# A change to a kernel

A Trainium2 kernel in raw Bass. Each change is traced through the code before it is run; then its result is given, and at the end why.

## The inputs

From the reference program:

~~~python
kernel_name = 'mk_metaformer_d1_conv_nchw256_r2_1e14a9'
~~~

The reference program's inputs, by name, type and shape:

~~~text
x: float32 [32, 128, 56, 56]
L0_conv_w: float32 [128, 128, 3, 3]
L0_conv_b: float32 [128]
L0_conv_gamma: float32 [128]
L0_conv_beta: float32 [128]
L0_ffn_attention_mask: float32 [8, 1, 1, 2048]
L0_ffn_wr: float32 [128, 1]
L0_ffn_br: float32 [1]
L0_ffn_w1: float32 [128, 512]
L0_ffn_b1: float32 [512]
L0_ffn_w2: float32 [512, 128]
L0_ffn_b2: float32 [128]
~~~

## The kernel

This version passes the check below. Parts that the changes do not touch are left out, as marked.

~~~python
import numpy as np
import concourse.bass as bass
from concourse import mybir
from contextlib import ExitStack
C = 128
SIDE = 56
TOK = SIDE * SIDE
ROWS = 8
T = ROWS * SIDE
NCH = TOK // T
TAPS = 9
PAD = SIDE + 2
TILE = 112
NT = TOK // TILE
TPG = T // TILE
HID = 512
NB = HID // C
TOP = max(1, int(0.5 * TOK)) - 1
HALF = (NCH + 1) // 2
CAND = 16
SUB = C // CAND
SLEN = TOK // SUB
# ... lines 23 to 28 stand in the diff
    t = np.zeros((C, K_END), np.float32)
    p, q = np.arange(C)[:, None], np.arange(C)[None, :]
    t[:, K_ID:K_ID + C] = p == q
    t[:, K_CEN:K_CEN + C] = (p == q) - 1.0 / C
    t[:, K_CAND:K_CAND + CAND - 1] = p % CAND == q[:, 1:CAND]
    t[:, K_STRI:K_STRI + C] = p < q
    t[:, K_TRIU:K_TRIU + MR_COLS] = p <= q[:, :MR_COLS]
    t[:, K_ONES:K_ONES + C] = 1.0
    t[:, K_CIDX] = np.arange(C) % CAND
    t[:, K_MHALF:K_END] = -0.5
    return t
POS = 2 * NB * NCH
# ... lines 41 to 45 left out
BASE_AT = [34, 42, 52, 58, 65, 73, 79]
ROUTER_AT = [15, 16, 17, 20, 21, 23, 27]
COUNT_AT = [35, 39, 42, 46, 50, 53, 58, 61]
# ... lines 49 to 57 stand in the diff
    bf16, f16, i32 = mybir.dt.bfloat16, mybir.dt.float16, mybir.dt.int32
    ALU = mybir.AluOpType
    ACT = mybir.ActivationFunctionType
    AX = mybir.AxisListType
    x_v = x_in.rearrange("b c h w -> (b c) (h w)")
    out_v = out.rearrange("b c h w -> (b c) (h w)")
    y_dram = nc.dram_tensor("y_int", [n_img * C, TOK], f16).ap()
    w_dram = nc.dram_tensor("w_row", [n_img, TOK], f32).ap()
    with ExitStack() as ctx:
        def sb(name, shape, dt):
            return ctx.enter_context(nc.sbuf_tensor(name, shape, dt))
        def sem(name):
            return ctx.enter_context(nc.semaphore(name))
# ... lines 71 to 89 stand in the diff
        steps = sb("steps", [C, ROUNDS], f32)
        candc = sb("candc", [C, ROUNDS], f32)
        neg_b = sb("neg_b", [C, 1], f32)
        cand0 = sb("cand0", [C, 1], f32)
        alpha = sb("alpha", [C, 1], f32)
        bn_s = sb("bn_s", [C, 1], f32)
        bn_t = sb("bn_t", [C, 1], f32)
        xb = [sb(f"xb{b}", [C, TOK], f32) for b in range(2)]
# ... lines 98 to 131 stand in the diff
        cnt_c = sb("cnt_c", [C, 1], f16)
        cand_sel = sb("cand_sel", [C, CAND - 1], f16)
        reached = sb("reached", [C, CAND - 1], f32)
        ps = ctx.enter_context(nc.psum_tensor("ps", [C, 8, 512], f32))
        H_BANK, Y_BANK, T_BANK, BC0, BC1 = 0, 4, 5, 6, 7
        CEN_BANK, CONV_BANK = 0, 2
        ties_sb = mk[:, 2, :]
        cnt_ps = ps[:, T_BANK, 0:CAND - 1]
        off_ps = ps[0:MR_ROWS, T_BANK, T:T + 1]
        cw_loaded = sem("cw_loaded")
        kt_loaded = sem("kt_loaded")
        x0_begun = sem("x0_begun")
# ... lines 144 to 151 stand in the diff
        abs_summed = sem("abs_summed")
        cw_signed = sem("cw_signed")
        cw_transposed = sem("cw_transposed")
# ... lines 155 to 175 left out
        var_ready = sem("var_ready")
# ... lines 177 to 180 left out
        rms_ready = sem("rms_ready")
        norm_rows_in = sem("norm_rows_in")
        bc_stats = sem("bc_stats")
        u_ready = sem("u_ready")
        t_ready = sem("t_ready")
        base_ready = sem("base_ready")
# ... lines 187 to 189 left out
        w_taken = sem("w_taken")
# ... lines 191 to 195 left out
        search_step = sem("search_step")
# ... lines 197 to 199 left out
        ties_copied = sem("ties_copied")
        ties_scanned = sem("ties_scanned")
        gate_ready = sem("gate_ready")
# ... lines 203 to 211 stand in the diff
        out_ready = sem("out_ready")
        out_saved = [sem(f"out_saved{b}") for b in range(2)]
        def wait_count(eng, semaphore, value):
            if not (isinstance(value, int) and value <= 0):
                eng.wait_ge(semaphore, value)
        def pairs(eng, body, first, last, lo, hi):
            for n in range(lo, first):
                body(n, n % 2)
            turns = (last - first) // 2
            with eng.Fori(0, turns) as k:
                body(k * 2 + first, first % 2)
                body(k * 2 + (first + 1), (first + 1) % 2)
            for n in range(first + 2 * turns, hi):
                body(n, n % 2)
        def is_int(n):
            return isinstance(n, int)
        def has(n, low=0, high=n_img):
            return not is_int(n) or low <= n < high
        def cut(t, c, size=T):
            return t[:, c * size:(c + 1) * size]
        LOW_PART_AT = [p + 1 for p in NORM_AT]
        def due(table, shift, n, b, pos):
            steps = [table] if is_int(table) else table
            found = []
            for at, m, mb in ((pos, n + shift, (b + shift) % 2), (pos + POS, n + shift - 1, (b + shift + 1) % 2)):
                if at in steps and has(m):
                    found.append((m, mb, steps.index(at)))
            return found
        def done(table, shift, n, pos):
            steps = [table] if is_int(table) else table
# ... lines 242 to 260 stand in the diff
        block = ctx.enter_context(nc.Block())
        @block.sync
        def _(sp):
            sp.dma_start(cw, cw_in.rearrange("o i h w -> o (i h w)")).then_inc(cw_loaded, 16)
            sp.dma_start(xb[0][:, 0:HALF * T], x_v[0:C, 0:HALF * T]).then_inc(x0_begun, 16)
# ... lines 266 to 272 stand in the diff
            sp.dma_start(br_c, br_in.rearrange("(a n) -> a n", a=1).to_broadcast([C, 1])).then_inc(params_in, 16)
            for j in range(NB):
                sp.dma_start(b1c[:, j:j + 1], b1_in[j * C:(j + 1) * C].rearrange("(c a) -> c a", a=1)
                             ).then_inc(params_in, 16)
            def load_x(n, b, part):
                sp.dma_start(xb[b][:, PART[part]], x_v[bass.ds(n * C, C), PART[part]]).then_inc(xy_in[b][part], 16)
            def load_y(n, b, part):
                sp.dma_start(y16[b][:, PART[part]], y_dram[bass.ds(n * C, C), PART[part]]
                             ).then_inc(xy_in[b][part], 16)
            def phase1(n, b):
                sp.wait_ge(split_ready, (n + 1) * NCH)
                if has(n + 2):
                    sp.dma_start(xb[b][:, :], x_v[bass.ds((n + 2) * C, C), :]).then_inc(x_in_s[b], 16)
                else:
                    for part in range(2):
                        load_x(n + 2 - n_img, b, part)
                sp.wait_ge(y_copied, (n + 1) * NCH)
                sp.dma_start(y_dram[bass.ds(n * C, C), :], y16[b][:, :]).then_inc(y_saved[b], 16)
            pairs(sp, phase1, 1, n_img - 2, 0, n_img)
            for b in range(2):
                sp.wait_ge(y_saved[b], 16 * (n_img // 2))
                sp.wait_ge(bn_taken, (n_img - 1 + b) * NCH)
                for part in range(2):
                    load_y(b, b, part)
            def store(n, b, part):
                sp.wait_ge(out_ready, n * NCH + (HALF, NCH)[part])
                sp.dma_start(out_v[bass.ds(n * C, C), PART[part]], yo[b][:, PART[part]]).then_inc(out_saved[b], 16)
            def phase2(n, b):
                if has(n + 2, 2):
                    sp.wait_ge(base_ready, n * NCH + HALF)
                    load_x(n + 2, b, 0)
# ... lines 304 to 320 stand in the diff
                                 wrow[:, :]).then_inc(w_saved, 16)
                    sp.wait_ge(w_saved, (n + 1) * 16)
                    w_n = w_dram[bass.ds(n, 1), :]
                    sp.dma_start(wse[:, :], w_n.rearrange("a (s t) -> s a t", s=SUB).to_broadcast([SUB, CAND, SLEN])
                                 ).then_inc(w_search_in, 16)
                    sp.dma_start(wk[:, :], w_n.rearrange("a (r t) -> (a r) t", t=MR_COLS)).then_inc(w_mask_in, 16)
                if has(n + 2, 2):
                    sp.wait_ge(base_ready, (n + 1) * NCH)
                    load_x(n + 2, b, 1)
                    load_y(n + 2, b, 1)
                if has(n - 1):
                    store(n - 1, 1 - b, 0)
                    store(n - 1, 1 - b, 1)
            pairs(sp, phase2, *P2, -2, n_img + 1)
            for b in range(2):
                sp.wait_ge(out_saved[b], 32 * (n_img // 2))
        @block.gpsimd
# ... lines 338 to 360 stand in the diff
                                                ALU.pow).then_inc(rstd_ready, 1)
                    for m, mb, c in due(RELU_AT, 2, n, b, pos):
                        residual(m, mb, c)
                    for m, mb, c in due(LOW_PART_AT, 1, n, b, pos):
                        if has(m - 1):
# ... lines 366 to 371 stand in the diff
            act.dma_start(kt[:, :], consts).then_inc(kt_loaded, 16)
            act.wait_ge(cw_centred, 1)
            nc.scalar.activation(cwa, cwc, ACT.Abs, accum_out=abs_sum).then_inc(abs_summed, 1)
            nc.scalar.activation(cws, cwc.rearrange("o (i t) -> o t i", t=TAPS),
                                 ACT.Sign).then_inc(cw_signed, 1)
            for t in range(TAPS):
                act.wait_ge(cw_transposed, t + 1)
                nc.scalar.activation(cwT[:, t, :], ps[:, t % 2, 0:C // 2].bitcast(bf16),
                                     ACT.Copy).then_inc(cw_ready, 1)
            def sign(n, b, c):
# ... lines 382 to 388 left out
                bank = CEN_BANK + (b + c) % 2
# ... lines 390 to 394 left out
            def phase1(n, b):
                for c in range(NCH):
                    act.wait_ge(conv_done, n * NCH + c + 1)
                    if c == 0 and has(n - 2):
                        act.wait_ge(y_saved[b], (n - b) * 8)
                        act.wait_ge(bn_taken, (n - 1) * NCH)
                    nc.scalar.activation(cut(y16[b], c), ps[:, CONV_BANK + (b + c) % 2, 0:T],
                                         ACT.Copy).then_inc(y_copied, 1)
                    if has(n + 1):
                        sign(n + 1, 1 - b, c)
            pairs(act, phase1, 3, n_img - 1, 0, n_img)
            act.wait_ge(coef_ready, 2)
            def phase2(n, b):
                for pos in range(POS):
                    slot, j = divmod(pos, 2 * NB)
                    if j < NB and has(n):
                        g = n * NCH + slot
# ... lines 412 to 425 stand in the diff
                        act.wait_ge(y_done, m * NCH + c + 1)
                        if c == 0 and has(m - 2):
                            act.wait_ge(out_saved[mb], (m - mb) * 16)
                        nc.scalar.activation(cut(yo[mb], c), ps[:, Y_BANK, 0:T], ACT.Identity,
                                             bias=b2_c).then_inc(y_taken, 1)
                    for m, mb, c in due(RELU_AT, 2, n, b, pos):
# ... lines 432 to 434 left out
                        nc.scalar.activation(zr[(mb + c) % 2][:, :], cut(y16[mb], c), ACT.Relu,
                                             bias=bn_t[:, :], scale=bn_s[:, :]).then_inc(relu_ready, 1)
                    for m, mb, c in due(LOW_PART_AT, 1, n, b, pos):
                        if has(m - 1):
                            act.wait_ge(h_done, ((m - 1) * NCH + c + 1) * NB)
                            act.wait_ge(w_done, m)
                        act.wait_ge(t_ready, m * NCH + c + 1)
                        nc.scalar.activation(cut(th, c), tr[(mb + c) % 2][:, :], ACT.Copy).then_inc(th_ready, 1)
            pairs(act, phase2, *P2, -2, n_img + 1)
        @block.vector
        def _(dve):
            done = [0]
            def link(ins):
                done[0] += 1
                ins.then_inc(prep, 1)
                dve.wait_ge(prep, done[0])
# ... lines 451 to 453 left out
            V.tensor_copy(centre_r[:, :], kt[:, K_CEN:K_CEN + C]).then_inc(tables_ready, 1)
            def split(n, b, c):
# ... lines 456 to 462 left out
                V.tensor_copy(xh[(b + c) % 2][:, :], cut(xb[b], c)).then_inc(xh_ready, 1)
            def split_low(n, b, c):
                dve.wait_ge(xh_ready, n * NCH + c + 1)
                V.tensor_tensor(xl[(b + c) % 2][:, :], cut(xb[b], c), xh[(b + c) % 2][:, :].bitcast(f32),
                                ALU.subtract).then_inc(split_ready, 1)
# ... lines 468 to 472 left out
            for t in range(TAPS):
                last = V.tensor_scalar(cwc3[:, :, t], cw3[:, :, t], wmean[:, t:t + 1], -1.0, ALU.subtract, ALU.max)
# ... lines 475 to 479 left out
            def batch_stats(n, b, c):
                g = n * NCH + c
                dve.wait_ge(y_copied, g + 1)
                V.bn_stats(bnst[:, bass.ds(g, 1), :], cut(y16[b], c)).then_inc(bn_taken, 1)
            def phase1(n, b):
                for c in range(NCH):
                    if has(n + 1):
                        split(n + 1, 1 - b, c)
                        split_low(n + 1, 1 - b, c)
                    if c:
                        batch_stats(n, b, c - 1)
                    elif has(n - 1):
# ... lines 492 to 509 stand in the diff
            dve.wait_ge(abs_summed, 1)
            link(V.tensor_scalar(alpha[:, :], abs_sum, 1.0 / (C * TAPS), None, ALU.mult))
            link(V.scalar_tensor_tensor(mean_y, bn_mv[:, 0:1], alpha[:, :], cb_c, ALU.mult, ALU.add))
            link(V.tensor_scalar(bn_ve, bn_mv[:, 1:2], alpha[:, :], alpha[:, :], ALU.mult, ALU.mult))
            V.tensor_scalar(bn_ve, bn_ve, EPS, None, ALU.add).then_inc(var_bn_ready, 1)
            link(V.tensor_tensor(bias_d, cb_c, mean_y, ALU.subtract))
            dve.wait_ge(bn_rooted, 1)
# ... lines 517 to 540 stand in the diff
                dve.wait_ge(stat_step, m * STAT_STEPS + j)
            def token_variance(m):
                dve.wait_ge(stats_taken, (m + 1) * NCH)
                V.tensor_tensor(mean2, st[:, :, 1], st[:, :, 4], ALU.add)
                link_stat(V.tensor_tensor(dif, st[:, :, 1], st[:, :, 4], ALU.subtract), m, 1)
# ... lines 546 to 552 stand in the diff
            def split_stats(m):
# ... lines 554 to 561 stand in the diff
                dve.wait_ge(bc_stats, 2 * g + 1)
                V.tensor_tensor(ur[ring][:, :], cut(xb[b], c), ps[:, BC0, 0:T], ALU.mult).then_inc(u_ready, 1)
            def centre_tokens(m, b, c):
                g = m * NCH + c
                ring = (b + c) % 2
                dve.wait_ge(bc_stats, 2 * g + 2)
                dve.wait_ge(u_ready, g + 1)
                wait_count(dve, th_ready, g - 1)
                wait_count(dve, tl_ready, g - 1)
                V.tensor_tensor(tr[ring][:, :], ur[ring][:, :], ps[:, BC1, 0:T], ALU.subtract).then_inc(t_ready, 1)
            def token_base(m, b, c):
# ... lines 573 to 585 stand in the diff
                    dve.wait_ge(w_search_in, (n + 1) * 16)
                else:
                    dve.wait_ge(search_step, n * SEARCH_STEPS + 3 * r)
                with nc.allow_low_precision(reason="integers up to SLEN"):
                    V.tensor_scalar(junk[:, :], wse[:, :], cand0[:, :] if r == 0 else cand_c, None, ALU.is_ge,
                                    ALU.add, accum_out=cnt_c[:, :]).then_inc(part_counts, 1)
            def choose(n, r):
                dve.wait_ge(counts_summed, n * ROUNDS + r + 1)
                V.tensor_scalar(reached[:, :], cnt_ps, float(TOP), None, ALU.is_ge, ALU.add,
# ... lines 595 to 606 stand in the diff
                ins.then_inc(mask_step, 1)
                dve.wait_ge(mask_step, n * MASK_STEPS + j)
            def find_ties(n):
                dve.wait_ge(w_mask_in, (n + 1) * 16)
                V.tensor_scalar(at_least, wk[:, :], lo_c[R, :], 0.0, ALU.subtract, ALU.is_ge)
                link_mask(V.tensor_scalar(above, wk[:, :], lo_c[R, :], steps[R, ROUNDS - 1:ROUNDS],
                                          ALU.subtract, ALU.is_ge), n, 1)
                link_mask(V.tensor_tensor(ties, at_least, above, ALU.subtract), n, 2)
                V.tensor_reduce(rowg_c[R, :], above, AX.X, ALU.add)
                V.tensor_reduce(rowe_c[R, :], ties, AX.X, ALU.add).then_inc(ties_ready, 1)
            def copy_ties(n):
                dve.wait_ge(ties_t, n + 1)
                V.tensor_copy(et[:, :], ps[0:MR_COLS, T_BANK, 0:MR_ROWS])
                V.tensor_copy(off_c[R, :], off_ps).then_inc(ties_copied, 1)
            def gates(n):
                dve.wait_ge(ties_scanned, n + 1)
                dve.wait_ge(ties_copied, n + 1)
                link_mask(V.tensor_scalar(keep, ps[R, T_BANK, C:C + MR_COLS], off_c[R, :], float(TOP),
                                          ALU.add, ALU.is_le), n, 3)
                link_mask(V.tensor_tensor(keep, keep, ties, ALU.mult), n, 4)
# ... lines 627 to 643 stand in the diff
                    rounds = due(COUNT_AT, 0, *at)
                    for m, mb, r in rounds:
                        choose(m, r)
                    for m, mb, _ in due(COUNT_AT[0] - 1, 0, *at):
                        count_above(m, 0)
                    for m, mb, _ in due(MASK_AT, 0, *at):
# ... lines 650 to 656 stand in the diff
                        scale_tokens(m, mb, c)
                    for m, mb, r in rounds:
                        raise_end(m, r)
                    for m, mb, c in due([p + 1 for p in NORM_AT], 1, *at):
                        centre_tokens(m, mb, c)
                    for m, mb, _ in due(STAT_AT - 1, 1, *at):
                        mean_over_std(m)
                    for m, mb, c in due(OUT_AT, -1, *at):
# ... lines 665 to 667 left out
                    for m, mb, _ in due(ROUTER_AT[-1] + 1, 0, *at):
                        take_router(m)
                    for m, mb, _ in due(VAR_AT, 1, *at):
# ... lines 671 to 678 stand in the diff
                        if r + 1 < ROUNDS:
                            count_above(m, r + 1)
                        else:
                            find_ties(m)
            pairs(dve, phase2, *P2, -1, n_img + 1)
        @block.tensor
        def _(pe):
            M = nc.tensor.matmul
# ... lines 687 to 693 left out
            def centre(n, b, c):
# ... lines 695 to 697 left out
                bank = ps[:, CEN_BANK + (b + c) % 2, 0:T]
                M(bank, centre_r[:, :], xh[(b + c) % 2][:, :], start=True, stop=False)
                M(bank, centre_r[:, :], xl[(b + c) % 2][:, :], start=False, stop=True).then_inc(centred, 1)
            def conv(n, b, c):
# ... lines 702 to 704 left out
                bank = ps[:, CONV_BANK + (b + c) % 2, 0:T].rearrange("p (r w) -> p r w", w=SIDE)
                for t in range(TAPS):
                    dy, dx = divmod(t, 3)
                    last = M(bank, cwT[:, t, :], sg[b][:, c * ROWS + dy:c * ROWS + dy + ROWS, dx:dx + SIDE],
                             start=t == 0, stop=t == TAPS - 1)
                last.then_inc(conv_done, 1)
            for c in range(NCH):
                centre(0, 0, c)
            def phase1(n, b):
                for c in range(NCH):
# ... lines 715 to 723 stand in the diff
                pe.wait_ge(x1_ready, m * NCH + c + 1)
                wait_count(pe, t_ready if c % 2 else u_ready, done(NORM_AT, 1, n, pos))
                if c % 2:
                    wait_count(pe, gated, done(OUT_AT, -1, n, pos))
                if c > 1:
                    pe.wait_ge(stats_taken, m * NCH + c - 1)
                for i in range(TPG):
                    lo = c * T + i * TILE
                    last = nc.tensor.transpose(ps[0:TILE, BC0 + c % 2, i * C:(i + 1) * C], xb[b][:, lo:lo + TILE], ident)
                last.then_inc(transposed, 1)
            def router(n, b, c):
                pe.wait_ge(tl_ready, n * NCH + c + 1)
                if c == 0 and has(n - 1):
                    pe.wait_ge(mask_step, (n - 1) * MASK_STEPS + 3)
                bank = ps[:, T_BANK, 0:T]
                for i, (w, t) in enumerate(((wsel_h, th), (wsel_h, tl), (wsel_l, th))):
                    last = M(bank, w[:, C - c:2 * C - c], cut(t, c), start=c == 0 and i == 0,
                             stop=c == NCH - 1 and i == 2)
                if c == NCH - 1:
                    last.then_inc(w_done, 1)
            def rows_of_stats(m, n, pos):
                pe.wait_ge(mr_ready, m + 1)
                wait_count(pe, u_ready, done(NORM_AT, 1, n, pos))
                for q in range(2):
                    last = nc.tensor.transpose(ps[0:NT, BC0, q * C:q * C + TILE], rm[:, q, :],
                                               ident[0:TILE, 0:TILE])
                last.then_inc(stat_rows, 1)
# ... lines 751 to 777 stand in the diff
                M(bank, w1_h[:, blk], cut(tl, c), start=False, stop=False)
                M(bank, w1_l[:, blk], cut(th, c), start=False, stop=True).then_inc(h_done, 1)
            def output(n, b, c, j):
                g = n * NCH + c
                if j == 0:
# ... lines 783 to 793 stand in the diff
                pe.wait_ge(part_counts, n * ROUNDS + r + 1)
                if r == 0:
                    pe.wait_ge(w_taken, n + 1)
                M(cnt_ps, cnt_c[:, :].to_broadcast([C, C]), cand_sel[:, :], start=True,
                  stop=True).then_inc(counts_summed, 1)
            def transpose_ties(n):
                pe.wait_ge(ties_ready, n + 1)
                R = slice(0, MR_ROWS)
                nc.tensor.transpose(ps[0:MR_COLS, T_BANK, 0:MR_ROWS], ties_sb, ident[R, R])
                M(off_ps, kt[R, K_ONES:K_ONES + MR_ROWS], rowg_c[R, :], start=True, stop=False)
                M(off_ps, kt[R, K_STRI:K_STRI + MR_ROWS], rowe_c[R, :], start=False, stop=True).then_inc(ties_t, 1)
# ... lines 805 to 808 left out
            def phase2(n, b):
                for pos in range(POS):
# ... lines 811 to 817 left out
                    at = (n, b, pos)
# ... lines 819 to 852 left out
~~~

## The check

Each version is built for the chip and then run in the instruction-level simulator with its race detector on. The run must end, and the outputs must be finite and agree with the reference within bounds. A version can fail by a data race, a semaphore race, a deadlock, NaN or inf, wrong values, a read of memory that it has not written, or a refusal by the build. The simulator fills memory that was never written with NaN and refuses most reads of bytes that still belong to an earlier tile.

## Change 1, to the kernel above

~~~diff
--- before.py
+++ after.py
@@ -23,6 +23,9 @@
 ROUNDS = 8
 MR_ROWS, MR_COLS = 98, 32
 EPS = 1e-5
+PIECES = 3
+T_SCALE = 1024.0
+W_TOP = 2.0 ** 14
 K_ID, K_CEN, K_STRI, K_TRIU, K_ONES, K_CAND, K_CIDX, K_MHALF, K_END = (
     0, 128, 256, 384, 416, 544, 560, 561, 561 + NT)
 def constants():
@@ -49,9 +52,6 @@
 MASK_AT = 66
 SCAN_AT = 69
 OUT_AT = [19, 24, 29, 33, 38, 45, 52]
-LOW_LAG = 4
-POOL_LOW_BLOCKS = ((0, 1, 2, 3), (1,), (2,), (0, 1, 2, 3), (0, 1, 3), (0, 1, 2, 3), (0, 1, 2, 3))
-POOL_LOW = [(c, j) for c, blocks in enumerate(POOL_LOW_BLOCKS) for j in blocks]
 def block_kernel(nc, consts, x_in, cw_in, cb_in, gamma_in, beta_in, wr_in, br_in, w1_in, b1_in,
                  w2_in, b2_in, out, n_img):
     f32, f32r = mybir.dt.float32, mybir.dt.float32r
@@ -71,19 +71,26 @@
         kt = sb("kt", [C, K_END], f32)
         ident = kt[:, K_ID:K_ID + C]
         centre_r = sb("centre_r", [C, C], f32r)
-        ones_r = sb("ones_r", [C, C], f32r)
+        ones_b = sb("ones_b", [C, C], bf16)
         cwT = sb("cwT", [C, TAPS, C], bf16)
-        w1_h = sb("w1_h", [C, HID], f32r)
-        w1_l = sb("w1_l", [C, HID], f32r)
-        w2_h = sb("w2_h", [C, NB, C], f32r)
-        w2_l = sb("w2_l", [C, NB, C], f32r)
+        w1_h = sb("w1_h", [C, HID], f16)
+        w1_l = sb("w1_l", [C, HID], f16)
+        w1_s = sb("w1_s", [C, HID], f32)
+        w2_c = sb("w2_c", [C, NB, C], f32)
         b1c = sb("b1c", [C, NB], f32)
         cols = sb("cols", [C, 8], f32)
         cb_c, gamma_c, beta_c, b2_c, wr_c, br_c = (cols[:, i:i + 1] for i in range(6))
-        wsel_h = sb("wsel_h", [C, 2 * C], f32r)
-        wsel_l = sb("wsel_l", [C, 2 * C], f32r)
+        wsel_h = sb("wsel_h", [C, 2 * C], f16)
+        wsel_l = sb("wsel_l", [C, 2 * C], f16)
+        wr_s = sb("wr_s", [C, 1], f32)
+        norms = sb("norms", [C, 2], f32)
+        roots = sb("roots", [C, 2], f32)
+        up = sb("up", [C, 2], f32)
+        undo = sb("undo", [C, 2], f32)
         sm = sb("sm", [C, 32], f32)
-        (wr2, bound2, bound, half, abs_sum, bn_ve, bn_r, mean_y, bias_d) = (sm[:, i:i + 1] for i in range(9))
+        (bound, abs_sum, bn_ve, bn_r, mean_y, bias_d) = (sm[:, i:i + 1] for i in range(6))
+        half = sm[:, 6:8]
+        squares = sm[:, 8:10]
         wmean = sm[:, 16:16 + TAPS]
         bn_mv = sm[:, 26:28]
         ident_b = sb("ident_b", [C, C], bf16)
@@ -98,34 +105,33 @@
         y16 = [sb(f"y16{b}", [C, TOK], f16) for b in range(2)]
         base = [sb(f"base{b}", [C, TOK], f32) for b in range(2)]
         yo = [sb(f"yo{b}", [C, TOK], f32) for b in range(2)]
-        th = sb("th", [C, TOK], f32r)
-        tl = sb("tl", [C, TOK], f32r)
+        th = sb("th", [C, TOK], f16)
+        tl = sb("tl", [C, TOK], f16)
         sg = [yo[b][:, 0:PAD * PAD // 2].bitcast(bf16).rearrange("p (r w) -> p r w", w=PAD) for b in range(2)]
         bnst = base[0][:, 0:n_img * NCH * 6].rearrange("p (g s) -> p g s", s=6)
-        xh = [th[:, b * T:(b + 1) * T] for b in range(2)]
-        xl = [tl[:, b * T:(b + 1) * T] for b in range(2)]
+        xh = [sb(f"xh{b}", [C, T], f32r) for b in range(2)]
+        xl = [sb(f"xl{b}", [C, T], f32r) for b in range(2)]
         zr = [sb(f"zr{b}", [C, T], f32) for b in range(2)]
         ur = [sb(f"ur{b}", [C, T], f32) for b in range(2)]
         tr = [sb(f"tr{b}", [C, T], f32) for b in range(2)]
-        hs = sb("hs", [C, NB, T], f32)
-        hh = [sb(f"hh{b}", [C, NB, T], f32r) for b in range(2)]
-        hl = [sb(f"hl{b}", [C, NB, T], f32r) for b in range(2)]
+        hs = [sb(f"hs{b}", [C, NB, T], f32) for b in range(2)]
         cw, cwc = (o[:, TOK - C * TAPS:TOK] for o in yo)
         cwa = base[1][:, 0:C * TAPS]
         cws = base[1][:, C * TAPS:C * TAPS * 3 // 2].bitcast(bf16).rearrange("o (t i) -> o t i", i=C)
         w1_f = base[1][:, 2 * C * TAPS:2 * C * TAPS + HID]
-        w2_f = base[0][:, TOK - HID:TOK].rearrange("p (n d) -> p n d", d=C)
-        rows = sb("rows", [C, TOK], f32r)
+        rows = sb("rows", [C, TOK], bf16)
         st = sb("st", [TILE, NT, 6], f32)
         stw = sb("stw", [TILE, 6, NT], f32)
         rm = sb("rm", [TILE, 2, NT], f32)
-        rms = sb("rms", [NT, 2, 2, TILE], f32r)
+        rms = sb("rms", [NT, PIECES, 2, TILE], bf16)
+        rrest = sb("rrest", [NT, 2, TILE], f32)
         wrow = sb("wrow", [NCH, T], f32)
         wse = sb("wse", [C, SLEN], f32)
         junk = sb("junk", [C, SLEN], bf16)
         wk = sb("wk", [MR_ROWS, MR_COLS], f32)
         mk = sb("mk", [MR_ROWS, 8, MR_COLS], f32)
-        mks = sb("mks", [MR_ROWS, 2, MR_COLS], f32r)
+        mks = sb("mks", [MR_ROWS, PIECES, MR_COLS], bf16)
+        grest = sb("grest", [MR_ROWS, MR_COLS], f32)
         et = sb("et", [MR_COLS, MR_ROWS], f32)
         srch = sb("srch", [C, 8], f32)
         lo_c, cand_c, rowg_c, rowe_c, off_c, idx_c = (srch[:, i:i + 1] for i in range(6))
@@ -144,8 +150,8 @@
         params_in = sem("params_in")
         prep = sem("prep")
         prep_pool = sem("prep_pool")
-        wr2_ready = sem("wr2_ready")
-        wr2_summed = sem("wr2_summed")
+        squares_ready = sem("squares_ready")
+        squares_summed = sem("squares_summed")
         bound_ready = sem("bound_ready")
         bound_rooted = sem("bound_rooted")
         cw_centred = sem("cw_centred")
@@ -203,9 +209,7 @@
         gate_rows_in = sem("gate_rows_in")
         bc_gate = sem("bc_gate")
         h_done = sem("h_done")
-        hh_ready = sem("hh_ready")
-        hl_dve = sem("hl_dve")
-        hl_pool = sem("hl_pool")
+        h_ready = sem("h_ready")
         y_done = sem("y_done")
         y_taken = sem("y_taken")
         gated = sem("gated")
@@ -242,19 +246,7 @@
             if is_int(n):
                 return sum((m - shift) * POS + p < n * POS + pos for m in range(n_img) for p in steps)
             return (n + shift) * len(steps) + (sum(p < pos for p in steps) - sum(p - POS >= pos for p in steps))
-        low_blocks = {True: sorted(POOL_LOW),
-                      False: sorted({(c, j) for c in range(NCH) for j in range(NB)} - set(POOL_LOW))}
-        def wait_low(eng, n, c, j):
-            on_pool = (c, j) in POOL_LOW
-            rank, total = low_blocks[on_pool].index((c, j)), len(low_blocks[on_pool])
-            eng.wait_ge(hl_pool if on_pool else hl_dve, n * total + rank + 1)
-        def low_hidden(eng, ops, n, b, pos, on_pool):
-            c, j = divmod(pos - LOW_LAG, 2 * NB)
-            if j < NB and c >= 0 and ((c, j) in POOL_LOW) == on_pool and has(n):
-                eng.wait_ge(hh_ready, (n * NCH + c) * NB + j + 1)
-                ops.tensor_tensor(hl[(b + c) % 2][:, j, :], hs[:, j, :], hh[(b + c) % 2][:, j, :].bitcast(f32),
-                                  ALU.subtract).then_inc(hl_pool if on_pool else hl_dve, 1)
-        MASK_STEPS = 7
+        MASK_STEPS = 9
         PART = (slice(0, HALF * T), slice(HALF * T, TOK))
         P1 = (1, n_img - 1)
         P2 = (3, n_img - 3)
@@ -266,7 +258,7 @@
             sp.dma_start(xb[0][:, HALF * T:TOK], x_v[0:C, HALF * T:TOK]).then_inc(x_in_s[0], 16)
             sp.dma_start(xb[1][:, :], x_v[C:2 * C, :]).then_inc(x_in_s[1], 16)
             sp.dma_start(w1_f, w1_in).then_inc(params_in, 16)
-            sp.dma_start(w2_f, w2_in.rearrange("(n p) d -> p n d", p=C)).then_inc(params_in, 16)
+            sp.dma_start(w2_c[:, :, :], w2_in.rearrange("(n p) d -> p n d", p=C)).then_inc(params_in, 16)
             for i, p in enumerate((cb_in, gamma_in, beta_in, b2_in)):
                 sp.dma_start(cols[:, i:i + 1], p.rearrange("(c a) -> c a", a=1)).then_inc(params_in, 16)
             sp.dma_start(wr_c, wr_in).then_inc(params_in, 16)
@@ -304,17 +296,15 @@
                     load_y(n + 2, b, 0)
                 if has(n - 1):
                     sp.wait_ge(gate_ready, n)
-                    for s in range(2):
-                        sp.dma_start(rows[64 + s:65 + s, :].bitcast(f32)
-                                     .rearrange("a (r t) -> a r t", t=MR_COLS),
-                                     mks[:, s, :].bitcast(f32)).then_inc(gate_rows_in, 16)
+                    for s in range(PIECES):
+                        sp.dma_start(rows[64 + s:65 + s, :].rearrange("a (r t) -> a r t", t=MR_COLS),
+                                     mks[:, s, :]).then_inc(gate_rows_in, 16)
                 if has(n + 1):
                     sp.wait_ge(rms_ready, n + 2)
                     for q in range(2):
-                        for s in range(2):
-                            sp.dma_start(rows[32 * q + s:32 * q + s + 1, :].bitcast(f32)
-                                         .rearrange("a (j p) -> a j p", p=TILE),
-                                         rms[:, s, q, :].bitcast(f32)).then_inc(norm_rows_in, 16)
+                        for s in range(PIECES):
+                            sp.dma_start(rows[32 * q + s:32 * q + s + 1, :].rearrange("a (j p) -> a j p", p=TILE),
+                                         rms[:, s, q, :]).then_inc(norm_rows_in, 16)
                 if has(n):
                     sp.wait_ge(w_taken, n + 1)
                     sp.dma_start(w_dram[bass.ds(n, 1), :].rearrange("a (c t) -> (a c) t", t=T),
@@ -338,23 +328,28 @@
         def _(pool):
             for b in range(2):
                 nc.gpsimd.memset(sg[b], 0.0).then_inc(border_clear, 1)
-            nc.gpsimd.memset(wsel_h[:, :].bitcast(f32), 0.0).then_inc(prep_pool, 1)
-            nc.gpsimd.memset(wsel_l[:, :].bitcast(f32), 0.0).then_inc(prep_pool, 1)
+            nc.gpsimd.memset(wsel_h[:, :], 0.0).then_inc(prep_pool, 1)
+            nc.gpsimd.memset(wsel_l[:, :], 0.0).then_inc(prep_pool, 1)
+            pool.wait_ge(bound_ready, 1)
+            nc.gpsimd.tensor_tensor(roots[:, :], norms[:, :], half, ALU.pow).then_inc(bound_rooted, 1)
             pool.wait_ge(var_bn_ready, 1)
             nc.gpsimd.tensor_tensor(bn_r, bn_ve, kt[:, K_MHALF:K_MHALF + 1], ALU.pow).then_inc(bn_rooted, 1)
-            pool.wait_ge(bound_ready, 1)
-            nc.gpsimd.tensor_tensor(bound, bound2, half, ALU.pow).then_inc(bound_rooted, 1)
             def residual(n, b, c):
                 pool.wait_ge(relu_ready, n * NCH + c + 1)
                 nc.gpsimd.tensor_tensor(cut(xb[b], c), cut(xb[b], c), zr[(b + c) % 2][:, :],
                                         ALU.add).then_inc(x1_ready, 1)
             def low_part(n, b, c):
                 pool.wait_ge(th_ready, n * NCH + c + 1)
-                nc.gpsimd.tensor_tensor(cut(tl, c), tr[(b + c) % 2][:, :], cut(th, c).bitcast(f32),
+                nc.gpsimd.tensor_tensor(cut(tl, c), tr[(b + c) % 2][:, :], cut(th, c),
                                         ALU.subtract).then_inc(tl_ready, 1)
+            def add_base(m, b, c):
+                g = m * NCH + c
+                pool.wait_ge(gated, g + 1)
+                pool.wait_ge(base_ready, g + 1)
+                nc.gpsimd.tensor_tensor(cut(yo[b], c), cut(yo[b], c), cut(base[b], c),
+                                        ALU.add).then_inc(out_ready, 1)
             def phase2(n, b):
                 for pos in range(POS):
-                    low_hidden(pool, nc.gpsimd, n, b, pos, True)
                     for m, mb, _ in due(VAR_AT + 1, 1, n, b, pos):
                         pool.wait_ge(var_ready, m + 1)
                         nc.gpsimd.tensor_tensor(rm[:, 0, :], stw[:, 5, :], kt[0:TILE, K_MHALF:K_END],
@@ -366,6 +361,8 @@
                             pool.wait_ge(h_done, ((m - 1) * NCH + c + 1) * NB)
                             pool.wait_ge(w_done, m)
                         low_part(m, mb, c)
+                    for m, mb, c in due([p + 1 for p in OUT_AT], -1, n, b, pos):
+                        add_base(m, mb, c)
             pairs(pool, phase2, *P2, -2, n_img + 1)
         @block.scalar
         def _(act):
@@ -412,14 +409,9 @@
                         act.wait_ge(h_done, g * NB + j + 1)
                         if j == 0:
                             wait_count(act, y_done, g - 1)
-                        if slot > 0:
-                            wait_low(act, n, slot - 1, j)
-                        elif has(n - 1):
-                            wait_low(act, n - 1, NCH - 1, j)
-                        nc.scalar.activation(hs[:, j, :], ps[:, H_BANK + j, 0:T],
-                                             ACT.Gelu_apprx_tanh, bias=b1c[:, j:j + 1])
-                        nc.scalar.activation(hh[(b + slot) % 2][:, j, :], ps[:, H_BANK + j, 0:T],
-                                             ACT.Gelu_apprx_tanh, bias=b1c[:, j:j + 1]).then_inc(hh_ready, 1)
+                        nc.scalar.activation(hs[(b + slot) % 2][:, j, :], ps[:, H_BANK + j, 0:T],
+                                             ACT.Gelu_apprx_tanh, bias=b1c[:, j:j + 1],
+                                             scale=undo[:, 1:2]).then_inc(h_ready, 1)
                     if j == 2 * NB - 1 and (has(n) and slot > 0 or slot == 0 and has(n - 1)):
                         c = (slot - 1) % NCH
                         m, mb = (n, b) if slot > 0 else (n - 1, 1 - b)
@@ -492,18 +484,40 @@
                         batch_stats(n - 1, 1 - b, NCH - 1)
             phase1(0, 0)
             dve.wait_ge(params_in, 16 * N_PARAMS)
-            V.tensor_tensor(wr2, wr_c, wr_c, ALU.mult).then_inc(wr2_ready, 1)
+            V.tensor_copy(cand_sel[:, :], kt[:, K_CAND:K_CAND + CAND - 1])
+            V.tensor_copy(ones_b[:, :], kt[:, K_ONES:K_ONES + C])
             V.memset(half, 0.5)
-            V.tensor_copy(cand_sel[:, :], kt[:, K_CAND:K_CAND + CAND - 1])
-            V.tensor_copy(w1_h[:, :], w1_f)
-            V.tensor_copy(w2_h[:, :, :], w2_f)
-            V.tensor_copy(ones_r[:, :], kt[:, K_ONES:K_ONES + C])
+            V.tensor_tensor(squares[:, 0:1], wr_c, wr_c, ALU.mult)
+            link(V.tensor_tensor(w1_s[:, :], w1_f, w1_f, ALU.mult))
+            V.tensor_reduce(squares[:, 1:2], w1_s[:, :], AX.X, ALU.add).then_inc(squares_ready, 1)
+            phase1(1, 1)
+            dve.wait_ge(squares_summed, 1)
+            link(V.tensor_scalar(norms[:, :], ps[:, BC0, 0:2], float(C), 1e-30, ALU.mult, ALU.add))
+            V.tensor_scalar(norms[:, 1:2], norms[:, 1:2], 1.0 / C, None, ALU.mult).then_inc(bound_ready, 1)
+            phase1(2, 0)
+            dve.wait_ge(bound_rooted, 1)
+            link(V.tensor_scalar(undo[:, :].bitcast(i32), roots[:, :].bitcast(i32), 0x7F800000, None,
+                                 ALU.bitwise_and))
+            link(V.tensor_scalar(undo[:, :], undo[:, :], 1.0 / W_TOP, None, ALU.mult))
+            link(V.reciprocal(up[:, :], undo[:, :]))
+            V.tensor_scalar(undo[:, :], undo[:, :], 1.0 / T_SCALE, None, ALU.mult)
+            V.tensor_scalar(w1_s[:, :], w1_f, up[:, 1:2], None, ALU.mult)
+            link(V.tensor_scalar(wr_s[:, :], wr_c, up[:, 0:1], None, ALU.mult))
             dve.wait_ge(prep_pool, 2)
-            link(V.tensor_copy(wsel_h[:, C:C + 1], wr_c))
-            V.tensor_tensor(w1_l[:, :], w1_f, w1_h[:, :].bitcast(f32), ALU.subtract)
-            V.tensor_tensor(w2_l[:, :, :], w2_f, w2_h[:, :, :].bitcast(f32), ALU.subtract)
-            link(V.tensor_tensor(wsel_l[:, C:C + 1], wr_c, wsel_h[:, C:C + 1].bitcast(f32), ALU.subtract))
-            pairs(dve, phase1, *P1, 1, n_img)
+            V.tensor_copy(w1_h[:, :], w1_s[:, :])
+            link(V.tensor_copy(wsel_h[:, C:C + 1], wr_s[:, :]))
+            V.tensor_tensor(w1_l[:, :], w1_s[:, :], w1_h[:, :], ALU.subtract)
+            link(V.tensor_tensor(wsel_l[:, C:C + 1], wr_s[:, :], wsel_h[:, C:C + 1], ALU.subtract))
+            link(V.scalar_tensor_tensor(lo_c, br_c, -1.0, br_c, ALU.mult, ALU.max))
+            link(V.tensor_tensor(bound, roots[:, 0:1], lo_c, ALU.add))
+            link(V.tensor_scalar(bound.bitcast(i32), bound.bitcast(i32), 0x7F800000, None, ALU.bitwise_and))
+            link(V.tensor_scalar(neg_b[:, :], bound, -2.0, None, ALU.mult))
+            for r in range(ROUNDS):
+                last = V.tensor_scalar(steps[:, r:r + 1], neg_b[:, :], -2.0 / CAND ** (r + 1), None, ALU.mult)
+            link(last)
+            link(V.tensor_scalar(candc[:, :], steps[:, :], kt[:, K_CIDX:K_CIDX + 1], None, ALU.mult))
+            link(V.tensor_tensor(cand0[:, :], neg_b[:, :], candc[:, 0:1], ALU.add))
+            pairs(dve, phase1, 3, n_img - 1, 3, n_img)
             batch_stats(n_img - 1, (n_img - 1) % 2, NCH - 1)
             dve.wait_ge(bn_taken, n_img * NCH)
             link(V.bn_aggr(bn_mv, bnst[:, :, :]))
@@ -517,24 +531,12 @@
             link(V.tensor_tensor(bn_r, bn_r, gamma_c, ALU.mult))
             V.tensor_tensor(bn_s[:, :], bn_r, alpha[:, :], ALU.mult).then_inc(coef_ready, 1)
             V.scalar_tensor_tensor(bn_t[:, :], bias_d, bn_r, beta_c, ALU.mult, ALU.add).then_inc(coef_ready, 1)
-            dve.wait_ge(wr2_summed, 1)
-            V.tensor_scalar(bound2, ps[:, BC0, 0:1], float(C), 1e-30, ALU.mult, ALU.add).then_inc(bound_ready, 1)
-            link(V.scalar_tensor_tensor(lo_c, br_c, -1.0, br_c, ALU.mult, ALU.max))
-            dve.wait_ge(bound_rooted, 1)
-            link(V.tensor_tensor(bound, bound, lo_c, ALU.add))
-            link(V.tensor_scalar(bound.bitcast(i32), bound.bitcast(i32), 0x7F800000, None, ALU.bitwise_and))
-            link(V.tensor_scalar(neg_b[:, :], bound, -2.0, None, ALU.mult))
-            for r in range(ROUNDS):
-                last = V.tensor_scalar(steps[:, r:r + 1], neg_b[:, :], -2.0 / CAND ** (r + 1), None, ALU.mult)
-            link(last)
-            link(V.tensor_scalar(candc[:, :], steps[:, :], kt[:, K_CIDX:K_CIDX + 1], None, ALU.mult))
-            link(V.tensor_tensor(cand0[:, :], neg_b[:, :], candc[:, 0:1], ALU.add))
             def tile_stats(m, c):
                 dve.wait_ge(transposed, m * NCH + c + 1)
                 for i in range(TPG):
                     last = V.bn_stats(st[:, c * TPG + i, :], ps[0:TILE, BC0 + c % 2, i * C:(i + 1) * C])
                 last.then_inc(stats_taken, 1)
-            STAT_STEPS = 4
+            STAT_STEPS = 6
             mean2, dif, m2sum, sq, var_c, ve_c = (stw[:, i, :] for i in range(6))
             def link_stat(ins, m, j):
                 ins.then_inc(stat_step, 1)
@@ -546,7 +548,8 @@
                 V.tensor_tensor(m2sum, st[:, :, 2], st[:, :, 5], ALU.add)
                 link_stat(V.tensor_tensor(sq, dif, dif, ALU.mult), m, 2)
                 link_stat(V.scalar_tensor_tensor(var_c, sq, C / 4.0, m2sum, ALU.mult, ALU.add), m, 3)
-                V.tensor_scalar(ve_c, var_c, 1.0 / C, EPS, ALU.mult, ALU.add).then_inc(var_ready, 1)
+                V.tensor_scalar(ve_c, var_c, 1.0 / C / T_SCALE ** 2, EPS / T_SCALE ** 2, ALU.mult,
+                                ALU.add).then_inc(var_ready, 1)
             def mean_over_std(m):
                 dve.wait_ge(rstd_ready, m + 1)
                 V.scalar_tensor_tensor(rm[:, 1, :], mean2, 0.5, rm[:, 0, :], ALU.mult, ALU.mult).then_inc(mr_ready, 1)
@@ -554,8 +557,9 @@
                 dve.wait_ge(stat_rows, m + 1)
                 src = ps[0:NT, BC0, 0:2 * C].rearrange("j (q p) -> j q p", q=2)[:, :, 0:TILE]
                 link_stat(V.tensor_copy(rms[:, 0, :, :], src), m, 4)
-                V.tensor_tensor(rms[:, 1, :, :], src, rms[:, 0, :, :].bitcast(f32),
-                                ALU.subtract).then_inc(rms_ready, 1)
+                link_stat(V.tensor_tensor(rrest[:, :, :], src, rms[:, 0, :, :], ALU.subtract), m, 5)
+                link_stat(V.tensor_copy(rms[:, 1, :, :], rrest[:, :, :]), m, 6)
+                V.tensor_tensor(rms[:, 2, :, :], rrest[:, :, :], rms[:, 1, :, :], ALU.subtract).then_inc(rms_ready, 1)
             def scale_tokens(m, b, c):
                 g = m * NCH + c
                 ring = (b + c) % 2
@@ -573,13 +577,16 @@
                 g = m * NCH + c
                 ring = (b + c) % 2
                 dve.wait_ge(t_ready, g + 1)
-                V.tensor_tensor(cut(base[b], c), cut(xb[b], c), tr[ring][:, :], ALU.add).then_inc(base_ready, 1)
+                if has(m - 2):
+                    dve.wait_ge(out_ready, (m - 2) * NCH + c + 1)
+                V.scalar_tensor_tensor(cut(base[b], c), tr[ring][:, :], 1.0 / T_SCALE, cut(xb[b], c), ALU.mult,
+                                       ALU.add).then_inc(base_ready, 1)
             def take_router(n):
                 dve.wait_ge(w_done, n + 1)
                 if has(n - 1):
                     dve.wait_ge(w_saved, n * 16)
-                V.tensor_scalar(wrow[:, :], ps[0:NCH, T_BANK, 0:T], br_c[0:NCH, :], None,
-                                ALU.add).then_inc(w_taken, 1)
+                V.tensor_scalar(wrow[:, :], ps[0:NCH, T_BANK, 0:T], undo[0:NCH, 0:1], br_c[0:NCH, :],
+                                ALU.mult, ALU.add).then_inc(w_taken, 1)
             SEARCH_STEPS = 3 * ROUNDS - 1
             def count_above(n, r):
                 if r == 0:
@@ -595,12 +602,12 @@
                                 accum_out=idx_c).then_inc(search_step, 1)
             def raise_end(n, r):
                 dve.wait_ge(search_step, n * SEARCH_STEPS + 3 * r + 1)
-                V.scalar_tensor_tensor(lo_c, idx_c, steps[:, r:r + 1], neg_b[:, :] if r == 0 else lo_c,
-                                       ALU.mult, ALU.add).then_inc(search_step, 1)
+                V.tensor_scalar(lo_c, idx_c, steps[:, r:r + 1], neg_b[:, :] if r == 0 else lo_c,
+                                ALU.mult, ALU.add).then_inc(search_step, 1)
             def next_candidate(n, r):
                 dve.wait_ge(search_step, n * SEARCH_STEPS + 3 * r + 2)
                 if r + 1 < ROUNDS:
-                    V.tensor_tensor(cand_c, lo_c, candc[:, r + 1:r + 2], ALU.add).then_inc(search_step, 1)
+                    V.tensor_scalar(cand_c, lo_c, candc[:, r + 1:r + 2], None, ALU.add).then_inc(search_step, 1)
             above, at_least, ties, keep, chosen, gate = (mk[:, i, :] for i in range(6))
             R = slice(0, MR_ROWS)
             def link_mask(ins, n, j):
@@ -627,17 +634,14 @@
                 link_mask(V.tensor_tensor(chosen, above, keep, ALU.add), n, 5)
                 link_mask(V.tensor_tensor(gate, chosen, wk[:, :], ALU.mult), n, 6)
                 link_mask(V.tensor_copy(mks[:, 0, :], gate), n, 7)
-                V.tensor_tensor(mks[:, 1, :], gate, mks[:, 0, :].bitcast(f32), ALU.subtract).then_inc(gate_ready, 1)
+                link_mask(V.tensor_tensor(grest[:, :], gate, mks[:, 0, :], ALU.subtract), n, 8)
+                link_mask(V.tensor_copy(mks[:, 1, :], grest[:, :]), n, 9)
+                V.tensor_tensor(mks[:, 2, :], grest[:, :], mks[:, 1, :], ALU.subtract).then_inc(gate_ready, 1)
             def apply_gate(m, b, c):
                 g = m * NCH + c
                 dve.wait_ge(bc_gate, g + 1)
                 dve.wait_ge(y_taken, g + 1)
                 V.tensor_tensor(cut(yo[b], c), cut(yo[b], c), ps[:, BC1, 0:T], ALU.mult).then_inc(gated, 1)
-            def add_base(m, b, c):
-                g = m * NCH + c
-                dve.wait_ge(gated, g + 1)
-                dve.wait_ge(base_ready, g + 1)
-                V.tensor_tensor(cut(yo[b], c), cut(yo[b], c), cut(base[b], c), ALU.add).then_inc(out_ready, 1)
             def phase2(n, b):
                 for pos in range(POS):
                     at = (n, b, pos)
@@ -650,7 +654,6 @@
                         copy_ties(m)
                     for m, mb, _ in due(SCAN_AT, 0, *at):
                         gates(m)
-                    low_hidden(dve, V, n, b, pos, False)
                     for m, mb, c in due(TRANSPOSE_AT, 1, *at):
                         tile_stats(m, c)
                     for m, mb, c in due(NORM_AT, 1, *at):
@@ -671,8 +674,6 @@
                         token_variance(m)
                     for m, mb, _ in due(STAT_AT, 1, *at):
                         split_stats(m)
-                    for m, mb, c in due([p + 1 for p in OUT_AT], -1, *at):
-                        add_base(m, mb, c)
                     for m, mb, c in due(BASE_AT, 1, *at):
                         token_base(m, mb, c)
                     for m, mb, r in rounds:
@@ -715,9 +716,10 @@
                     conv(n, b, c)
                     if has(n + 1):
                         centre(n + 1, 1 - b, c)
-            pairs(pe, phase1, *P1, 0, n_img)
-            pe.wait_ge(wr2_ready, 1)
-            M(ps[:, BC0, 0:1], kt[:, K_ONES:K_ONES + C], wr2, start=True, stop=True).then_inc(wr2_summed, 1)
+            phase1(0, 0)
+            pe.wait_ge(squares_ready, 1)
+            M(ps[:, BC0, 0:2], kt[:, K_ONES:K_ONES + C], squares, start=True, stop=True).then_inc(squares_summed, 1)
+            pairs(pe, phase1, *P1, 1, n_img)
             pe.wait_ge(y_copied, n_img * NCH)
             pe.wait_ge(bn_taken, n_img * NCH)
             def transposes(m, b, c, n, pos):
@@ -751,27 +753,27 @@
             def spread_stats(m, b, c, n, pos):
                 g = m * NCH + c
                 if c == 0:
-                    pe.wait_ge(norm_rows_in, (m + 1) * 64)
+                    pe.wait_ge(norm_rows_in, (m + 1) * 2 * PIECES * 16)
                 wait_count(pe, u_ready, g)
                 wait_count(pe, stats_taken, done(TRANSPOSE_AT, 1, n, pos + 1))
                 wait_count(pe, rms_ready, done(STAT_AT, 1, n, pos + 1))
-                M(ps[:, BC0, 0:T], ones_r[0:2, :], cut(rows[0:2, :], c), start=True, stop=True).then_inc(bc_stats, 1)
+                M(ps[:, BC0, 0:T], ones_b[0:PIECES, :], cut(rows[0:PIECES, :], c), start=True, stop=True).then_inc(bc_stats, 1)
                 wait_count(pe, t_ready, g)
                 wait_count(pe, gated, done(OUT_AT, -1, n, pos + 1))
-                M(ps[:, BC1, 0:T], ones_r[32:34, :], cut(rows[32:34, :], c), start=True, stop=True).then_inc(bc_stats, 1)
+                M(ps[:, BC1, 0:T], ones_b[32:32 + PIECES, :], cut(rows[32:32 + PIECES, :], c), start=True, stop=True).then_inc(bc_stats, 1)
             def spread_gates(m, b, c, n, pos):
                 g = m * NCH + c
                 if c == 0:
-                    pe.wait_ge(gate_rows_in, (m + 1) * 32)
+                    pe.wait_ge(gate_rows_in, (m + 1) * PIECES * 16)
                 wait_count(pe, gated, g)
                 wait_count(pe, t_ready, done(NORM_AT, 1, n, pos))
                 wait_count(pe, stats_taken, done(TRANSPOSE_AT, 1, n, pos + 1))
-                M(ps[:, BC1, 0:T], ones_r[64:66, :], cut(rows[64:66, :], c), start=True, stop=True).then_inc(bc_gate, 1)
+                M(ps[:, BC1, 0:T], ones_b[64:64 + PIECES, :], cut(rows[64:64 + PIECES, :], c), start=True, stop=True).then_inc(bc_gate, 1)
             def hidden(n, b, c, j):
                 g = n * NCH + c
                 if j == 0:
                     pe.wait_ge(tl_ready, g + 1)
-                wait_count(pe, hh_ready, (g - 1) * NB + j + 1)
+                wait_count(pe, h_ready, (g - 1) * NB + j + 1)
                 bank = ps[:, H_BANK + j, 0:T]
                 blk = slice(j * C, (j + 1) * C)
                 M(bank, w1_h[:, blk], cut(th, c), start=True, stop=False)
@@ -783,11 +785,8 @@
                     wait_count(pe, y_taken, g)
                 first, final = j == 0, j == NB - 1
                 bank = ps[:, Y_BANK, 0:T]
-                wait_low(pe, n, c, j)
-                high, low = hh[(b + c) % 2][:, j, :], hl[(b + c) % 2][:, j, :]
-                M(bank, w2_h[:, j, :], high, start=first, stop=False)
-                M(bank, w2_h[:, j, :], low, start=False, stop=False)
-                last = M(bank, w2_l[:, j, :], high, start=False, stop=final)
+                pe.wait_ge(h_ready, g * NB + j + 1)
+                last = M(bank, w2_c[:, j, :], hs[(b + c) % 2][:, j, :], start=first, stop=final)
                 if j == NB - 1:
                     last.then_inc(y_done, 1)
             def sum_counts(n, r):
~~~

### Trace

1. The hunks, in order.
- Constants: PIECES, T_SCALE, W_TOP are added; the LOW_LAG and POOL_LOW tables go.
- Buffers: `ones_b` bf16; `w1_h/w1_l`, `wsel_*`, `th/tl` f16; `w1_s`, `w2_c` f32; `norms/roots/up/undo`, and a new `sm` layout. `xh/xl` get their own memory, `hs` becomes two buffers, `hh/hl` vanish. `rows`, `rms`, `mks` become bf16 in three pieces, with `rrest` and `grest`.
- Semaphores: `squares_*` replace `wr2_*`, `h_ready` replaces `hh_ready/hl_*`. MASK_STEPS becomes 9, STAT_STEPS 6.
- SP: `w2_c` load; three row DMAs per gate, six per norm.
- Pool: `roots` pow comes first; `low_hidden` goes; `add_base` arrives.
- ACT: one Gelu with `scale=undo[:, 1:2]`.
- DVE: setup is split around phase1(1,1) and phase1(2,0); scaled statistics; search operations in tensor_scalar form.
- PE: phase1(0,0), the squares matmul, then the loop; three-row spreads; one fp32 matmul per output block.

2. Space. `th/tl` fall from 25,088 to 12,544 bytes per partition, `rows` from 12,544 to 6,272, and the `hs/hh/hl` group from 35,840 to 14,336. The separate `xh/xl` add 7,168; `w2_c` takes 2,048 where two copies took 4,096. The total shrinks.

3. Can the moved setup deadlock? PE runs phase1(0,0), then `pe.wait_ge(squares_ready, 1)`. DVE gives that after its own phase1(0,0), whose `batch_stats(0, 5)` needs y_copied 6, so only convs of image 0. The last statistic of image 0 is in phase1(1). DVE then runs phase1(1,1), which needs PE beyond the squares matmul, and PE is released by then. `squares_summed` follows from that matmul. Pool waits only for `bound_ready` before the `roots` pow, and `var_bn_ready` comes after it on both engines. No cycle.

4. Loop ranges: `pairs(dve, phase1, 3, n_img - 1, 3, n_img)`. With even n_img, turns is (n_img-4)/2, first parity 1. The remainder is n_img-1 with parity 1. Images 0, 1, 2, then 3 to n_img-1 each run once. PE has 0, then P1 from 1: the same cover.

5. Setup data. `squares[:, 0:1]`, then the linked `w1_s` square, then the reduce that increments `squares_ready`. Both columns are written before the increment on a strict FIFO engine, and the link wait stands between the w1_s write and the reduce. `half` is sm 6:8, `squares` 8:10, `wmean` 16:25, `bn_mv` 26:28: no overlap. Pool reads `half` and `norms` after `bound_ready`, which follows both. Is `w1_f` still alive? It is base[1] columns 2304 to 2815; the statistics sit in base[0], and token bases are written in phase 2. `w1_s` is overwritten only after the reduce. The unlinked `w1_s` scale is followed by a linked `wr_s`, whose completion wait covers it before `w1_h` reads it.

6. Is the scaling consistent? undo = 2^floor(log2 root)/2^14 and up = 1/undo, exact. For w1 the root is the norm of the whole matrix, so |w1*up| < 2^15, inside fp16. For wr the root has an extra sqrt(128), so it is smaller still. undo is then divided by 1024. Variance is `1.0 / C / T_SCALE ** 2`, EPS likewise, so rstd and mean*rstd both carry 1024; |t| is at most about 11.3*1024 = 11,600, inside fp16. Gelu takes `undo[:, 1:2]`, the router multiplies by `undo[0:NCH, 0:1]` then adds br_c, and token_base multiplies by 1/1024. All three users undo it. High and low fp16 parts carry about 22 bits, and three bf16 pieces about 24.

7. Operands. A VectorE instruction may have one PSUM tensor input; `take_router` has one, with two fp32 pointer scalars. The Trainium skill's VectorE page asks that two pointer scalars share a dtype, and raise_end and take_router both do. Matmuls pair f16 with f16, bf16 with bf16, fp32 with fp32. Outputs are 448 fp32 columns, within a bank. Row operands start at partitions 0, 32, 64 in both `ones_b` and `rows`. Pool touches no PSUM.

8. The hidden buffer. `hs[(b + slot) % 2]` is rewritten by chunk g after chunk g-2. At j == 0 ACT has `wait_count(act, y_done, g - 1)`, so chunks 0 to g-2 are finished. NCH is 7, odd, so the parity of g equals b+slot across images. PE reads after `h_ready` g*NB+j+1; the H bank is reused after (g-1)*NB+j+1. For g=0 the wait is skipped or nonpositive; for g=2 it is 1. PE's schedule of output calls is left out, but h_ready for (g,j) needs hidden (g,j), and the old wait on the low part needed that and more.

9. `add_base` on Pool. It waits `gated` g+1 and `base_ready` g+1, so DVE's writes of yo and base are complete. Which access lost DVE program order? token_base of image m overwrites base[b] read for image m-2. The new `dve.wait_ge(out_ready, (m - 2) * NCH + c + 1)` closes it. Does that wait jam? In iteration n, token_base of n+1 starts at positions 34, 42, 52, and the rest falls to iteration n+1. Outputs of n-1 are on Pool at 20, 25, 30, 34, 39, 46, 53 of iteration n. Each comes earlier than its partner: 20 before 34, 25 before 42, 53 before 79. The gate for n-1 needs nothing from that later base. For images 0 and 1 the wait is absent.

10. yo afterward: SP stores after `out_ready`, now Pool's increment attached to the add itself; ACT refills after `out_saved` (m-mb)*16. xb reload still hangs on `base_ready`, and add_base does not read xb.

11. Row pieces. gate_rows_in rises 48 per image, matched by `(m + 1) * PIECES * 16`; norm_rows_in 96, matched by `2 * PIECES * 16`. Can image m+1's DMAs mix into the count? gate_ready for m+1 comes after DVE's apply_gate of m, hence after bc_gate and the full 48. That also orders the rewrite of `mks` and `rows`. For norms, bc_stats similarly precedes the next split. The DMA page's warning about two DMAs sharing a count is met, since PE waits for the full sum with no later group in flight.

12. Step counters. token_variance uses 1 to 3, split_stats 4 to 6: six per image. find_ties 1 and 2, gates 3 to 9: nine per image. The router wait for step 3 still means the `keep` read of T_BANK. Both `src` reads of BC0 precede `rms_ready`.

13. Weights for PE: `w2_c` arrives by params_in, which DVE awaits before squares_ready, and PE awaits that. `w1_*` and `wsel_*` precede DVE's t_ready, then th_ready, then tl_ready, which PE awaits; `undo` precedes `coef_ready` for ACT. raise_end with lo_c as scalar and output computes the same idx*step+lo.

14. Weighing: nothing printed leads to a failure. The riskiest new access is Pool's read of base[b] in add_base against DVE's rewrite two images later, closed by the `out_ready` wait in token_base. What remains is the unprinted PE schedule and builder checks on narrow outputs. The forecast is a pass.

Verdict before the run: it passes the check (chance of passing: 80 in 100).

### Result

The version passed the check. It also gave the right result on a Trainium2 chip.

## Why change 1 passed

A near version failed with a data race:

~~~text
RaceCondition: Single-core race (core 0)
WRITE(base0) without proper synchronization with prior op READ(base0) which is Pool instruction #55, but this WRITE is only synchronized with Pool instructions through #53.
Prior Instruction I-555 :  PL TensorTensor wait:S[base_ready]>=2 out=[dt.float32@yo0_set+448:[[3136, 128], [1, 448]]] in=[dt.float32@yo0_set+448:[[3136, 128], [1, 448]], dt.float32@base0_set+448:[[3136, 128], [1, 448]]] op=AluOpType.add  update:S[out_ready]++1
[cut]
~~~

From that version to this one:

~~~diff
--- before.py
+++ after.py
@@ -578,4 +578,6 @@
                 ring = (b + c) % 2
                 dve.wait_ge(t_ready, g + 1)
+                if has(m - 2):
+                    dve.wait_ge(out_ready, (m - 2) * NCH + c + 1)
                 V.scalar_tensor_tensor(cut(base[b], c), tr[ring][:, :], 1.0 / T_SCALE, cut(xb[b], c), ALU.mult,
                                        ALU.add).then_inc(base_ready, 1)
~~~

The riskiest edit moves `add_base` from `nc.vector` to `nc.gpsimd`. Before, the add that reads `base[b]` and the `token_base` that overwrites it two images later were both on the Vector queue. Now Pool reads and DVE writes, and the engines meet only through semaphores (overview page).

The line that keeps it right is `dve.wait_ge(out_ready, (m - 2) * NCH + c + 1)`, under `if has(m - 2):`. Pool's add increments `out_ready`, so the wait covers the completed read of that chunk.

The near version lacks just those two lines. Its message names the read: I-555, Pool instruction #55, an add on `base0_set+448` that waits `S[base_ready]>=2`. That is image 0, chunk 1. The unsynchronized write of base0 is not printed in full. It is likely `token_base` for image 2, chunk 1, whose other waits reach Pool only through #53. With the line, that write needs `out_ready` 0 * 7 + 1 + 1 = 2, which the add of chunk 1 supplies.

The wait does not jam: the adds for m-2 stand at positions 20 to 53, and the matching bases at 34 to 79, each add earlier than its partner. The rule comes from the code and the message. The near version was not run on a chip.

The trace in hindsight. The forecast was right. Step 9 decided it: it asked which access lost Vector program order, named the rewrite of `base[b]`, and closed it with the `out_ready` wait that the near version lacks. Recounted, its positions hold: 20 before 34, 25 before 42, 30 before 52, up to 53 before 79.

The other numbers hold too: 35,840 bytes down to 14,336, 48 and 96 increments, six statistic steps, nine mask steps.



Step 8 rested partly on the left-out PE schedule, and step 14 left that and the builder's checks on narrow outputs open. The pass settles both for the checker, and the correct chip run shows a right result there.

To carry over. When an operation moves from the engine that also overwrites its input to another engine, look for the wait that makes the later overwrite follow the moved read's completion, and check with the schedule positions that this wait can be met.
